# A change to a kernel

A Trainium2 kernel in raw Bass. Each change is traced through the code before it is run; then its result is given, and at the end why.

## The inputs

From the reference program:

~~~python
kernel_name = 'mk_xattn_ffn_d4_seqx_r8_631e70'
~~~

The reference program's inputs, by name, type and shape:

~~~text
x: float32 [64, 64, 128]
ctx_1024: float32 [64, 64, 128]
mask_Bx1xSxS2_ff0: float32 [64, 1, 64, 64]
L0_xattn_wq: float32 [128, 128]
L0_xattn_bq: float32 [128]
L0_xattn_wk: float32 [128, 128]
L0_xattn_bk: float32 [128]
L0_xattn_wv: float32 [128, 128]
L0_xattn_bv: float32 [128]
L0_xattn_wo: float32 [128, 128]
L0_xattn_bo: float32 [128]
L0_xattn_time_decay: float32 []
L0_ffn_router_w: float32 [8, 128]
L0_ffn_w1: float32 [8, 128, 512]
L0_ffn_w2: float32 [8, 512, 128]
L1_ffn_gate_w: float32 [8, 128]
L1_ffn_gate_b: float32 [8]
L1_ffn_W1: float32 [8, 128, 512]
L1_ffn_b1: float32 [8, 512]
L1_ffn_W2: float32 [8, 512, 128]
L1_ffn_b2: float32 [8, 128]
L2_xattn_wq: float32 [128, 16, 8]
L2_xattn_wk: float32 [128, 16, 8]
L2_xattn_wv: float32 [128, 16, 8]
L2_xattn_wo: float32 [16, 8, 128]
L2_ffn_weight: float32 [128, 128]
L2_ffn_bias: float32 [128]
L3_xattn_W_qa: float32 [8, 128, 128]
L3_xattn_b_qa: float32 [8, 128]
L3_xattn_W_ka: float32 [8, 128, 128]
L3_xattn_b_ka: float32 [8, 128]
L3_xattn_W_va: float32 [8, 128, 128]
L3_xattn_b_va: float32 [8, 128]
L3_xattn_W_qt: float32 [8, 128, 128]
L3_xattn_b_qt: float32 [8, 128]
L3_xattn_W_kt: float32 [8, 128, 128]
L3_xattn_b_kt: float32 [8, 128]
L3_xattn_W_vt: float32 [8, 128, 128]
L3_xattn_b_vt: float32 [8, 128]
L3_xattn_W_o: float32 [8, 128, 128]
L3_xattn_b_o: float32 [8, 128]
L3_xattn_W_ffn: float32 [8, 128, 128]
L3_xattn_b_ffn: float32 [8, 128]
L3_xattn_gamma: float32 [8, 128]
L3_xattn_beta: float32 [8, 128]
L3_xattn_gating_factor: float32 [8]
L3_ffn_scale: float32 [128]
L3_ffn_centroids: float32 [8, 128]
L3_ffn_up_w: float32 [8, 128, 512]
L3_ffn_down_w: float32 [8, 256, 128]
~~~

## The kernel

This version passes the check below. Parts that the changes do not touch are left out, as marked.

~~~python
from contextlib import ExitStack
import concourse.bass as bass
from concourse import mybir
ALU = mybir.AluOpType
ACT = mybir.ActivationFunctionType
F32 = mybir.dt.float32
AX_X = mybir.AxisListType.X
NT = 32
# ... lines 9 to 14 stand in the diff
ROW = ["bv0", "bo0", "bv3", "bo3", "bffn3", "b2ffn", "scale3"]
SM = ["r0", "r1", "c3", "gb", "revi", "nh"]
CST = {"ident": 128, "ones": 128, "tri": 128, "cos": 128, "sin": 128, "dist": 64, "causal": 64, "km8": 4, "km16": 2, "jm": 4, "DS": 128, "DG": 1, "e0": 16, "e1": 16, "chunk": 40}
class Sig:
    def __init__(self, sem, by, counts):
        self.sem, self.by, self.up = sem, by, (sem, by)
# ... lines 21 to 26 left out
class Eng:
    def __init__(self, e, own):
        self.e, self.own, self.n, self.met, self.prev = e, own, 0, {}, None
    def wait_ge(self, sig, stage, i):
        if i >= 0 and self.met.get(sig.sem.name, 0) < sig.at(stage, i):
            self.met[sig.sem.name] = sig.at(stage, i)
            self.e.wait_ge(sig.sem, sig.at(stage, i))
    def after(self, n):
        if self.met.get(self.own.name, 0) < n:
            self.met[self.own.name] = n
            self.e.wait_ge(self.own, n)
    def tick(self, ins):
        ins.then_inc(self.own, 1)
        self.n += 1
        return self.n
# ... lines 42 to 51 left out
def build(nc, x, ctx_in, mask, wsq, cols, rows, smalls, consts, wq2, w1a, w2a, w1b, w2b, b1, b2, upw, dnw, out):
    with ExitStack() as es:
        def sb(name, shape, dt=F32):
            return es.enter_context(nc.sbuf_tensor(name, shape, dt))
        def psum(name, n):
            return es.enter_context(nc.psum_tensor(name, [128, n], F32))
        def sig(name, by=1, **counts):
            return Sig(es.enter_context(nc.semaphore(name)), by, counts)
        V, S, G, T = nc.vector, nc.scalar, nc.gpsimd, nc.tensor
        X = sb("X", [128, NT, 128])
# ... lines 62 to 66 left out
        K = {n: sb("k_" + n, [128, c]) for n, c in CST.items()}
# ... lines 68 to 83 left out
        uni = sb("uni", [128, 12288])
# ... lines 85 to 101 left out
        carry = sb("carry", [128, 16])
        small = sb("small", [128, 160])
        pads = sb("pads", [128, 48])
# ... lines 105 to 126 stand in the diff
        def col(n):
            i = COL.index(n)
            return C[:, i:i + 1]
# ... lines 130 to 146 left out
        ld_bias = sig("ld_bias", 16, F1=2)
        ld_w = [sig(f"ld_w{e}", 16, F0=2, F1=2, F3=2) for e in range(8)]
        zeroed = sig("zeroed", 16, su=5)
        scat = [sig(f"scat{h}", 16, F0=32, F1=32, F3=32) for h in range(2)]
        fetched = [sig(f"fetched{i}", 16, F0=6, F1=4, F3=3) for i in range(4)]
        stored = [sig(f"stored{i}", 16, F0=12, F1=8, F3=5) for i in range(2)]
        gathered = [sig(f"gathered{i}", 16, F0=8, F1=8, F3=4) for i in range(8)]
        sent = sig("sent", 16, F3=8)
        s_csq, s_exp, s_zero = sig("s_csq", su=1), sig("s_exp", su=1), sig("s_zero", su=1)
        s_tr, s_cc, s_ny, s_nyc = sig("s_tr", su=8), sig("s_cc", su=8), sig("s_ny", su=1), sig("s_nyc", su=1)
        s_wq, s_wt, s_wc = sig("s_wq", su=1), sig("s_wt", su=1), sig("s_wc", su=1)
        per = {L: NT for L in ("A0", "A1", "A2", "A3")}
        pro = {L: NT for L in ("A0", "A2", "A3")}
# ... lines 160 to 169 left out
            sig(n, A3=NT) for n in ("a_ve2", "a_rs2", "a_xn2", "a_N", "a_Nc", "a_Z", "a_zb", "a_xz"))
        m_ve, m_rs = (sig(n, F0=NBK, F1=NBK, F2=NBK, F3=NBK) for n in ("m_ve", "m_rs"))
        f_xn, f_xT, f_xc = sig("f_xn", F0=NBK, F1=NBK, F2=NBK, F3=NBK), sig("f_xT", F0=NBK, F1=NBK, F2=NBK, F3=NBK), sig("f_xc", F0=NBK, F1=NBK, F2=NBK, F3=NBK)
# ... lines 173 to 183 stand in the diff
        n_tab, n_ht, n_hcA, n_hcV = sig("n_tab", F3=1), sig("n_ht", F3=39), sig("n_hcA", F3=19), sig("n_hcV", F3=20)
        own = {n: es.enter_context(nc.semaphore(n + "_own")) for n in ("sp", "pool", "act", "dve", "pe")}
        KINDS = {"A0": 0, "A1": 1, "A2": 2, "A3": 3}
        NEXT = {"A0": "F0", "A1": "F1", "A2": "F2", "A3": "F3"}
        def sp_setup(q):
            q.e.dma_start(ident[:, :], consts["ident"]).then_inc(*ld_id.up)
# ... lines 190 to 192 left out
            for n in CST:
                if n != "ident":
# ... lines 195 to 199 left out
            for i in range(4):
                q.e.dma_start(X[:, 8 * i:8 * i + 8, :], xv[:, 8 * i:8 * i + 8, :]).then_inc(*ld_x[i].up)
# ... lines 202 to 208 stand in the diff
        def sp_weights(q, L, wa, wb, dst2):
            for e in range(8):
# ... lines 211 to 219 stand in the diff
            q.wait_ge(f_yo, L, i)
            q.e.dma_start(SP[L][1][128 * c:128 * (c + n), :].rearrange("(c p) d -> p c d", p=128),
                          o.rearrange("p (c d) -> p c d", c=n)).then_inc(*stored[i % 2].up)
        def sp_sparse(q, L):
            groups = chunks(L)
            for h in range(2):
                q.wait_ge(scat[h], L, NT - 1)
            for i in range(3):
                sp_fetch(q, L, i, *groups[i][1:])
            for i in range(len(groups)):
                if i + 3 < len(groups):
                    sp_fetch(q, L, i + 3, *groups[i + 3][1:])
                sp_store(q, L, i, *groups[i][1:])
        def sp_nearest(q, L):
            q.wait_ge(scat[0], L, NT - 1)
# ... lines 235 to 244 left out
            for t in range(3, NT, 4):
                q.wait_ge(f_cb, L, t)
                q.e.dma_start(ov[:, t - 3:t + 1, :], X[:, t - 3:t + 1, :]).then_inc(*sent.up)
            q.wait_ge(sent, L, 7)
        def sp_program(e):
# ... lines 250 to 254 left out
            sp_sparse(q, "F0")
            sp_weights(q, "F1", w1b, w2b, W2)
            q.e.dma_start(B1[:, :, :], b1).then_inc(*ld_bias.up)
            q.e.dma_start(b2r[:, :, :], b2.unsqueeze(0).to_broadcast([128, 8, 128])).then_inc(*ld_bias.up)
            sp_sparse(q, "F1")
            q.e.dma_start(big2[:, 0:2048].rearrange("p (t k) -> p t k", t=NT), mv_).then_inc(*ld_mask.up)
            q.wait_ge(m_rs, "F2", NBK - 1)
            sp_weights(q, "F3", upw, dnw, W2n)
            sp_nearest(q, "F3")
        def chunks(L):
            out_ = []
            for e in range(8):
                c = e * (11 if L == "F0" else 5)
                for n in (4, 4, 3) if L == "F0" else (3, 2):
                    out_.append((e, c, n))
                    c += n
            return out_
# ... lines 272 to 277 stand in the diff
            v = Vb[i]
            if kind == 3:
# ... lines 280 to 284 left out
        def tile(t):
            return 0 <= t < NT
        def pe_setup(p):
            banks = [b0[:, :], b1p[:, :], b2p[:, :]]
            p.wait_ge(ld_id, "su", 1)
            for g in range(8):
                p.wait_ge(ld_ctx[g // 2], "su", 0)
                p.wait_ge(s_cc, "su", g - 3)
                for j in range(4):
                    ins = T.transpose(banks[g % 3][:, 128 * j:128 * j + 128], cin[:, 4 * g + j, :], ident[:, :])
# ... lines 295 to 297 left out
            T.matmul(b7[:, 0:8], ones[:, :], csq[:, :], start=True, stop=True).then_inc(*s_ny.up)
            p.wait_ge(s_wq, "su", 0)
            p.wait_ge(s_nyc, "su", 0)
            T.transpose(b7[:, 0:128], qv[5][:, 0:128], ident[:, :]).then_inc(*s_wt.up)
        def pe_attention(p, L, after):
# ... lines 303 to 305 left out
            def TR(t):
# ... lines 307 to 310 left out
                T.transpose(b0[:, 0:128], xn[t % 6][:, :], ident[:, :]).then_inc(*a_T.up)
            def PJ(t):
                ct = CT[:, 128 * t:128 * t + 128]
                if kind in (0, 2):
# ... lines 315 to 317 left out
                    T.matmul(b1p[:, 128:256], w_(f"L{kind}q"), xnT[t % 4][:, :], start=True, stop=True).then_inc(*a_QK.up)
# ... lines 319 to 382 left out
            def OTr(t):
# ... lines 384 to 390 left out
                T.transpose(b0[:, 0:128], O[t % 2], ident[:, :]).then_inc(*a_OT.up)
            def Y(t):
# ... lines 393 to 399 left out
                T.matmul(b2p[:, 0:128], OT[t % 2], w_(("L0o", "", "L2o", "o3")[kind]), start=True, stop=True).then_inc(*a_Y.up)
            def T2(t):
# ... lines 402 to 404 left out
                T.transpose(b0[:, 0:128], ty[t % 2], ident[:, :]).then_inc(*a_N.up)
            def Z(t):
# ... lines 407 to 410 left out
                T.matmul(b2p[:, 0:128], nT[t % 2], w_("ffn3"), start=True, stop=True).then_inc(*a_Z.up)
# ... lines 412 to 417 left out
            for s in range(NT + 5):
# ... lines 419 to 436 left out
                if two and tile(s - 4):
                    Z(s - 4)
# ... lines 439 to 457 stand in the diff
                p.wait_ge(f_xc, L, B)
                for j in range(4):
                    c = 8 * (4 * (B % 4) + j)
                    ins = T.matmul(LG[B // 4][:, c:c + 8], xT2[B % 2][:, 128 * j:128 * j + 128], sm(("r0", "r1")[kind]),
                                   start=True, stop=True)
                ins.then_inc(*f_lg.up)
            def logits(B):
                tb = (b0, b2p)[B % 2]
# ... lines 466 to 472 stand in the diff
                if B % 4 == 3:
                    products(B)
            def ranks(H):
                n = 16 * nc_
                p.wait_ge(f_oh, L, H)
                T.matmul(bP[:, 512 * H + 256:512 * H + 256 + n], ones[:, :], picks, start=True, stop=True)
                T.matmul(bP[:, 512 * H:512 * H + n], tri[:, :], picks, start=True, stop=True).then_inc(*f_rk.up)
            def up(i):
                e, c, n = groups[i]
# ... lines 482 to 485 left out
                for j in range(4):
# ... lines 487 to 492 left out
                    T.matmul(HB[j][:, 0:nt], W1[:, e, 128 * j:128 * j + 128], xT3, start=True, stop=True).then_inc(*f_up.up)
            def down(i):
                e, c, n = groups[i]
                h = uni[:, 2048 * (i % 2):2048 * (i % 2) + 2048].rearrange("p (c n) -> p c n", c=4)
                p.wait_ge(f_yo, L, i - 2)
# ... lines 498 to 514 left out
            p.wait_ge(f_gt, L, 1)
# ... lines 516 to 540 left out
        def pe_nearest(p, L):
            xr = uni[:, 0:4096].rearrange("p (t d) -> p t d", t=NT)
            xT2 = [uni[:, 6144 + 512 * i:6656 + 512 * i] for i in range(2)]
            tmp3 = uni[:, 7296 + 256 * 3:][:, 0:256]
            p.wait_ge(a_xz, "A3", NT - 1)
            for B in range(NBK + 1):
                if B < NBK:
                    tb = (b0, b2p)[B % 2]
# ... lines 549 to 561 left out
            T.matmul(b7[:, 0:256], ones[:, :], tmp3, start=True, stop=True).then_inc(*f_rk.up)
            T.matmul(b2p[:, 0:256], tri[:, :], tmp3, start=True, stop=True).then_inc(*f_rk.up)
# ... lines 564 to 569 left out
            def up(c):
# ... lines 571 to 573 left out
                T.matmul(HN[c % 3], xT3[c // 4 % 2][:, 128 * (c % 4):128 * (c % 4) + 128],
                         big1[:, bass.ds(expert[c] * 512, 512)], start=True, stop=True).then_inc(*f_up.up)
# ... lines 576 to 581 left out
            def down(c):
                g = c // 4
                p.wait_ge(n_hcV, L, c // 2) if c % 2 == 0 else p.wait_ge(n_hcA, L, c // 2)
                p.wait_ge(f_yo, L, g - 2)
# ... lines 586 to 603 left out
        def pe_program(e):
# ... lines 605 to 608 left out
            pe_attention(p, "A1", lambda: p.wait_ge(f_yo, "F0", 23))
            pe_sparse(p, "F1")
            pe_attention(p, "A2", lambda: p.wait_ge(f_yo, "F1", 15))
# ... lines 612 to 614 left out
        def act_setup(a):
            a.wait_ge(ld_const, "su", 17)
            S.activation(ratio[:, 0:1], col("gf"), ACT.Exp, scale=-1.0).then_inc(*s_exp.up)
# ... lines 618 to 621 left out
        def act_attention(a, L, after):
# ... lines 623 to 625 left out
            def TR(t):
# ... lines 627 to 638 left out
                S.activation(xnT[t % 4][:, :], b0[:, 0:128], ACT.Copy).then_inc(*a_Tc.up)
            def PJ(t):
                a.wait_ge(a_SC, L, t - 2)
                if kind in (0, 2):
                    a.wait_ge(a_QK, L, t)
                    a.wait_ge(a_Kx, L, t)
                    for j in range(4):
                        o = Qx[:, 512 * (t % 2) + 128 * j:512 * (t % 2) + 128 * j + 128]
                        ins = S.activation(o, b1p[:, 128:256], ACT.Identity,
                                           scale=(K["jm"] if kind == 0 else jm2)[:, j:j + 1],
# ... lines 649 to 674 left out
            def EX(t):
# ... lines 676 to 679 left out
                S.activation(sS[t % 2], sS[t % 2], ACT.Exp, scale=(1.0, 8 ** -0.5, 1.0, 0.25)[kind]).then_inc(*a_ex.up)
# ... lines 681 to 685 left out
            def OTr(t):
                if kind != 1:
                    a.wait_ge(a_OT, L, t)
                    a.wait_ge(a_Y, L, t - 2)
                    S.activation(OT[t % 2], b0[:, 0:128], ACT.Copy).then_inc(*a_Oc.up)
            def T2(t):
                a.wait_ge(a_N, L, t)
                a.wait_ge(a_Z, L, t - 2)
                S.activation(nT[t % 2], b0[:, 0:128], ACT.Identity, scale=col("gamma"), bias=col("beta")).then_inc(*a_Nc.up)
# ... lines 695 to 718 left out
        def act_turn(a, L, i, n):
            base = 6144 if L == "F3" else 8192
            a.wait_ge(f_et, L, i)
            if L == "F3":
                a.wait_ge(f_up, L, 4 * i - 5)
            else:
                a.wait_ge(f_up, L, 4 * (i - 2) + 3)
# ... lines 726 to 733 stand in the diff
                a.wait_ge(f_lg, L, B - 2)
                S.activation(xT2[B % 2], (b0, b2p)[B % 2][:, :], ACT.Copy).then_inc(*f_xc.up)
            def exps(H):
                a.wait_ge(f_ls, L, H)
                S.activation(r2, r0, ACT.Exp).then_inc(*f_le.up)
            def up(i):
                e, c, n = groups[i]
# ... lines 741 to 757 left out
            a.wait_ge(f_gt, L, 1)
# ... lines 759 to 766 left out
        def act_qlin(a, L):
            for B in range(NBK):
                a.wait_ge(f_xT, L, B)
                a.wait_ge(q_Y, L, B - 2)
                S.activation(uni[:, 9216 + 512 * (B % 2):9728 + 512 * (B % 2)], b0[:, :], ACT.Copy).then_inc(*f_xc.up)
        def act_nearest(a, L):
# ... lines 773 to 782 left out
            for i in range(NBK + 5):
# ... lines 784 to 797 left out
                if 0 <= B < NBK:
                    a.wait_ge(f_xT, L, B)
                    a.wait_ge(f_lg, L, B - 2)
                    S.activation(uni[:, 6144 + 512 * (B % 2):6656 + 512 * (B % 2)], (b0, b2p)[B % 2][:, :], ACT.Copy).then_inc(*f_xc.up)
# ... lines 802 to 818 left out
        def act_program(e):
# ... lines 820 to 823 left out
            act_attention(a, "A1", lambda: a.wait_ge(f_yo, "F0", 23))
            act_sparse(a, "F1")
            act_attention(a, "A2", lambda: a.wait_ge(f_yo, "F1", 15))
# ... lines 827 to 867 left out
        def dve_setup(d):
# ... lines 869 to 880 left out
            d.after(d.n)
            dve_round(15, wdT[:, :], qv[5][:, 0:128], 128, am[0], qv[0:5]).then_inc(*s_wq.up)
            V.memset(zero[:, :], 0.0).then_inc(*s_zero.up)
# ... lines 884 to 887 left out
        def dve_moments(d, F, B, done, L):
            mb = mvb[B]
            for j in range(4):
                d.wait_ge(done, L, 4 * B + j)
                n = d.tick(V.bn_stats(stb[j][:, :], X[:, 4 * B + j, :]))
            d.after(n)
            for j in range(4):
# ... lines 895 to 918 stand in the diff
            def LNa(t):
                d.after(stat[t])
                stat[t] = d.tick(V.bn_aggr(mv[t % 4][:, :], stt_[t % 4][:, :]))
            def LNv(t):
                d.after(stat[t])
                V.tensor_scalar(ve[t % 4][:, :], mv[t % 4][:, 1:2], 1e-5, None, ALU.add).then_inc(*a_ve.up)
            def LNb(t):
# ... lines 926 to 929 left out
                V.tensor_scalar(xn[t % 6][:, :], X[:, t, :], mv[t % 4][:, 0:1], rs[t % 4][:, :],
                                ALU.subtract, ALU.mult).then_inc(*a_xn.up)
            def PJ(t):
                km = K["km8"][:, :].unsqueeze(2).to_broadcast([128, 4, 128])
# ... lines 934 to 977 left out
            def SC(t):
# ... lines 979 to 992 left out
                elif kind == 1:
                    d.wait_ge(a_Pb, L, t - 2)
                    V.tensor_tensor(s3, p3, K["causal"][:, :].unsqueeze(1).to_broadcast([128, 16, 64]), ALU.mult).then_inc(*a_Se.up)
# ... lines 996 to 998 left out
                else:
# ... lines 1000 to 1002 left out
                    V.tensor_tensor(s3, p3, m_.unsqueeze(2).to_broadcast([128, nh, 1024 // nh]), ALU.subtract).then_inc(*a_Se.up)
# ... lines 1004 to 1040 left out
            def Y(t):
# ... lines 1042 to 1044 left out
                if kind == 3:
# ... lines 1046 to 1050 left out
                    n = d.tick(V.bn_stats(stt_[q][:, :], ty[t % 2]))
                    d.after(n)
                    n = d.tick(V.bn_aggr(mv[q][:, :], stt_[q][:, :]))
                    d.after(n)
# ... lines 1055 to 1058 left out
                V.tensor_tensor(X[:, t, :], X[:, t, :], b2p[:, 0:128], ALU.add).then_inc(*a_xr.up)
            def N2(t):
                q = 4 + t % 2
                d.wait_ge(a_rs2, L, t)
                V.tensor_scalar(ty[t % 2], ty[t % 2], mv[q][:, 0:1], rs[q][:, :], ALU.subtract, ALU.mult).then_inc(*a_xn2.up)
            def Z(t):
                d.wait_ge(a_Z, L, t)
# ... lines 1066 to 1074 stand in the diff
            LNb(0)
            LNb(1)
            PJ(0)
# ... lines 1078 to 1080 left out
            for s in range(NT + 5):
                if kind == 1 and tile(s - 1):
                    MX(s - 1)
                if tile(s - 4):
                    Y(s - 4)
                if tile(s + 1):
# ... lines 1087 to 1096 stand in the diff
                    LNa(s + 3)
                    LNv(s + 3)
                if tile(s):
# ... lines 1100 to 1110 left out
        def dve_sparse(d, L):
            kind = int(L == "F1")
            rows_ = 1408 if kind == 0 else 640
# ... lines 1114 to 1136 stand in the diff
                    return r[i][:, 0:16 * n].rearrange("p (t e) -> p t e", t=16)
                def s1(i):
                    return r[i][:, 0:16].unsqueeze(2)
                def bc(i):
                    return s1(i).to_broadcast([128, 16, 8])
                go = d.step
                revi = sm("revi").unsqueeze(1).to_broadcast([128, 16, 8])
                d.wait_ge(f_lg, L, 4 * H + 3)
                if kind == 1:
                    go(V.tensor_tensor, v3(0), lg, sm("gb").unsqueeze(1).to_broadcast([128, 16, 8]), ALU.add)
                else:
                    go(V.tensor_copy, v3(0), lg)
                go(V.tensor_reduce, s1(1), v3(0), AX_X, ALU.max)
                d.after(d.n)
                V.tensor_tensor(v3(0), v3(0), bc(1), ALU.subtract).then_inc(*f_ls.up)
                d.wait_ge(f_le, L, H)
                go(V.tensor_reduce, s1(3), v3(2), AX_X, ALU.add)
                go(V.reciprocal, s1(13), s1(3))
                go(V.tensor_tensor, v3(4), v3(2), bc(13), ALU.mult)
                oh = v3(8, 16)
                for c in range(2):
                    go(V.tensor_reduce, s1(5 + c), v3(4), AX_X, ALU.max)
# ... lines 1159 to 1164 stand in the diff
                        break
                    go(V.tensor_tensor, oh[:, :, 8 * c:8 * c + 8], v3(7), bc(9), ALU.is_equal)
                    if c == 0:
                        go(V.scalar_tensor_tensor, v3(4), oh[:, :, 0:8], -2.0, v3(4), ALU.mult, ALU.add)
                if kind == 0:
                    d.after(d.n)
                    V.tensor_tensor(v3(10), oh[:, :, 0:8], oh[:, :, 8:16], ALU.add).then_inc(*f_oh.up)
                n = 16 * nc_
                pad = 8 * nc_
                d.wait_ge(f_rk, L, H)
                go(V.tensor_copy, pre[0][:, pad:pad + n], bP[:, 512 * H + 256:512 * H + 256 + n])
                for k, st in enumerate((1, 2, 4, 8)):
                    u, v = pre[k % 2], pre[(k + 1) % 2]
                    go(V.tensor_tensor, v[:, pad:pad + n], u[:, pad:pad + n], u[:, pad - nc_ * st:pad + n - nc_ * st], ALU.add)
                go(V.tensor_tensor, pre[1][:, pad:pad + n], bP[:, 512 * H:512 * H + n], pre[0][:, pad - nc_:pad + n - nc_], ALU.add)
                rk = pre[1][:, pad:pad + n].rearrange("p (t e) -> p t e", t=16)
                go(V.tensor_tensor, rk, rk, carry[:, 0:nc_].unsqueeze(1).to_broadcast([128, 16, nc_]), ALU.add)
                if H == 0:
                    go(V.tensor_copy, carry[:, 0:nc_], pre[0][:, pad + n - nc_:pad + n])
                if kind == 0:
                    go(V.tensor_tensor, s1(13), s1(5), s1(6), ALU.add)
# ... lines 1186 to 1191 stand in the diff
                go(V.tensor_tensor, w16, oh, base[:, :].unsqueeze(1).to_broadcast([128, 16, 16]), ALU.mult)
                go(V.tensor_reduce, pc(32).unsqueeze(2), r[11][:, 0:256].rearrange("p (c e) -> p c e", e=8), AX_X, ALU.add)
                ds, dg = pc(64), r[13][:, 32:33]
                go(V.tensor_scalar, ds, K["DS"][:, 32 * H:32 * H + 32], K["DG"][:, 0:1], float(8 * rows_), ALU.add, ALU.add)
                go(V.tensor_scalar, dg, K["DG"][:, 0:1], float(8 * rows_), None, ALU.add)
# ... lines 1197 to 1201 left out
                go(V.tensor_reduce, pc(0).unsqueeze(2), r[11][:, 0:256].rearrange("p (c e) -> p c e", e=8), AX_X, ALU.add)
                kp = pc(96)
                go(V.tensor_scalar, kp, pc(0), cap, None, ALU.is_lt)
                go(V.tensor_tensor, pc(128), pc(0), pc(32), ALU.add)
                go(V.tensor_tensor, pc(160), pc(128), ds, ALU.subtract)
                go(V.tensor_tensor, pc(160), pc(160), kp, ALU.mult)
# ... lines 1208 to 1218 stand in the diff
                h = uni[:, 2048 * (i % 2):2048 * (i % 2) + 2048].rearrange("p (c n) -> p c n", c=4)
                d.wait_ge(f_dn, L, i - 2)
                d.wait_ge(ld_bias, L, 1)
# ... lines 1222 to 1239 stand in the diff
            for B in range(4):
                logits(B)
            route(0)
            for B in range(4, NBK):
                logits(B)
            d.wait_ge(f_gt, L, 0)
            route(1)
            for h in range(2):
                d.wait_ge(scat[h], L, NT - 1)
# ... lines 1249 to 1254 stand in the diff
        def dve_qlin(d, L):
            xn2 = [uni[:, 512 * i:512 * i + 512] for i in range(4)]
            xq = [uni[:, 2048 + 512 * i:2560 + 512 * i] for i in range(4)]
            bufs = [[uni[:, 4096 + 512 * (5 * i + j):4608 + 512 * (5 * i + j)] for j in range(5)] for i in range(2)]
            def norm(B):
                mb = mvb[B]
                d.wait_ge(m_rs, L, B)
                d.wait_ge(q_out, L, B - 4)
                for j in range(4):
                    ins = V.tensor_scalar(xn2[B % 4][:, 128 * j:128 * j + 128], X[:, 4 * B + j, :], mb[:, 2 * j:2 * j + 1],
                                          mb[:, 12 + j:13 + j], ALU.subtract, ALU.mult)
# ... lines 1266 to 1287 left out
            def second(B):
                xb = X[:, 4 * B:4 * B + 4, :].rearrange("p t d -> p (t d)")
                d.wait_ge(q_Y, L, B)
                d.wait_ge(q_xb, L, B)
                V.tensor_tensor(xb, xb, b1p[:, :], ALU.add).then_inc(*q_xr.up)
# ... lines 1293 to 1304 left out
        def dve_nearest(d, L):
# ... lines 1306 to 1308 left out
            pre = [uni[:, 9344 + 384 * i:9728 + 384 * i] for i in range(2)]
# ... lines 1310 to 1315 left out
            for i in range(NBK + 4):
# ... lines 1317 to 1319 left out
                if 0 <= B < NBK:
                    mb = mvb[B]
                    d.wait_ge(m_rs, L, B)
                    d.wait_ge(n_sq, L, B - 4)
                    d.wait_ge(f_xa, L, B - 4)
# ... lines 1325 to 1357 left out
            V.tensor_tensor(v3(tmp[3]), v3(tmp[2]), along(mn), ALU.is_equal).then_inc(*f_oh.up)
# ... lines 1359 to 1391 left out
            for i in range(NC + 4):
# ... lines 1393 to 1402 left out
                if 0 <= c < NC and c % 4 == size(c // 4) - 1:
# ... lines 1404 to 1408 left out
                    V.tensor_copy(uni[:, 9472 + 512 * (g % 2):][:, 0:n], YB[g % 2][:, 0:n]).then_inc(*f_yo.up)
            for t in range(NT):
                d.wait_ge(gathered[t % 8], L, t // 8)
                d.wait_ge(f_xa, L, t // 4)
                V.tensor_tensor(X[:, t, :], X[:, t, :], gb[t % 8][:, :], ALU.add).then_inc(*f_cb.up)
        def dve_program(e):
# ... lines 1415 to 1419 left out
            dve_sparse(d, "F0")
            dve_attention(d, "A1", "F0")
            dve_sparse(d, "F1")
            dve_attention(d, "A2", "F1")
            dve_qlin(d, "F2")
            dve_attention(d, "A3")
            dve_nearest(d, "F3")
        def pool_moments(g, F, B):
            mb = mvb[B]
# ... lines 1429 to 1440 stand in the diff
            after()
            for i in range(4):
                vb = vview(kind, i)
                if two:
                    g.alone()
                    g.raises(G.memset(Vb[i][:, 0:272], 1.0), a_vi, L, i)
                else:
                    g.alone()
                    g.step(G.memset, Vb[i], 0.0)
                    g.step(G.memset, vb[0:64, :, :, 0, 8:9], 1.0)
                    g.after(g.n)
                    g.raises(G.memset(vb[64:128, :, :, 1, 8:9], 1.0), a_vi, L, i)
# ... lines 1453 to 1458 stand in the diff
                g.wait_ge(a_ve, L, t)
                g.alone()
                g.raises(G.tensor_tensor(rs[t % 4][:, :], ve[t % 4][:, :], sm("nh")[:, 0:1], ALU.pow), a_rs, L, t)
            def XB(t):
                if kind == 0:
                    g.wait_ge(a_xn, L, t)
                    g.alone()
                    g.raises(G.tensor_tensor(X[:, t, :], X[:, t, :], row("bo0"), ALU.add), a_xb, L, t)
            def PJ(t):
# ... lines 1468 to 1472 left out
                g.raises(G.tensor_tensor(kt_, a4[:, :, 0, :], a4[:, :, 1, :], ALU.add), a_ks, L, t)
# ... lines 1474 to 1489 left out
            def SB(t):
# ... lines 1491 to 1493 left out
                g.raises(G.tensor_tensor(s3, s3, mx[t % 2][:, 0:16].unsqueeze(2).to_broadcast([128, 16, 64]), ALU.subtract), a_sb, L, t)
            def Y(t):
                if kind == 1:
                    g.wait_ge(a_On, L, t)
                    g.alone()
                    g.raises(G.tensor_tensor(X[:, t, :], X[:, t, :], O[t % 2], ALU.add), a_xr, L, t)
                elif two:
# ... lines 1501 to 1503 left out
                    g.raises(G.tensor_tensor(ty[2 + t % 2], xn[t % 6][:, :], row("bo3"), ALU.add), a_yb, L, t)
                    q = 4 + t % 2
                    g.wait_ge(a_ve2, L, t)
                    g.alone()
# ... lines 1508 to 1514 stand in the diff
                PJ(0)
                PR(0)
# ... lines 1517 to 1523 stand in the diff
                    Y(s - 4)
                if two and tile(s + 1):
# ... lines 1526 to 1532 left out
                if two and tile(s + 1):
                    PR(s + 1)
# ... lines 1535 to 1543 stand in the diff
                g.wait_ge(f_is, L, h)
                for t in range(16 * h, 16 * h + 16):
                    for c in range(2):
                        pool_scatter(g, L, t, c, h)
        def pool_qlin(g, L):
# ... lines 1549 to 1553 left out
            def second(B):
                xb = X[:, 4 * B:4 * B + 4, :]
                g.wait_ge(f_xn, L, B)
                g.alone()
                g.raises(G.tensor_tensor(xb, xb, row("b2ffn").unsqueeze(1).to_broadcast([128, 4, 128]), ALU.add), q_xb, L, B)
# ... lines 1559 to 1574 left out
        def pool_nearest(g, L):
            xnb = [uni[:, 4096 + 512 * i:4608 + 512 * i].rearrange("p (t d) -> p t d", t=4) for i in range(4)]
            r1, rr = small[:, 32:64], small[:, 64:96]
            for i in range(NBK + 2):
# ... lines 1579 to 1581 left out
                if 0 <= B < NBK:
                    xb = X[:, 4 * B:4 * B + 4, :]
# ... lines 1584 to 1597 left out
            for t in range(NT):
                g.wait_ge(f_cb, L, t - 8)
                G.indirect_dma_start(gb[t % 8][:, :], None, SP[L][1],
                                     bass.IndirectOffsetOnAxis(ap=idxS[:, t, 0:1], axis=0)).then_inc(*gathered[t % 8].up)
        def pool_program(e):
# ... lines 1603 to 1606 left out
            pool_attention(g, "A1", lambda: g.wait_ge(f_yo, "F0", 23), "F0")
            pool_sparse(g, "F1")
            pool_attention(g, "A2", lambda: g.wait_ge(f_yo, "F1", 15), "F1")
# ... lines 1610 to 1614 left out
        def _(e):
            sp_program(e)
        @block.gpsimd
        def _(e):
            pool_program(e)
        @block.scalar
        def _(e):
            act_program(e)
        @block.vector
        def _(e):
            dve_program(e)
        @block.tensor
        def _(e):
            pe_program(e)
def kernel(**inp):
# ... lines 1630 to 1650 left out
    wide = np.broadcast_to
# ... lines 1652 to 1695 left out
~~~

## The check

Each version is built for the chip and then run in the instruction-level simulator with its race detector on. The run must end, and the outputs must be finite and agree with the reference within bounds. A version can fail by a data race, a semaphore race, a deadlock, NaN or inf, wrong values, a read of memory that it has not written, or a refusal by the build. The simulator fills memory that was never written with NaN and refuses most reads of bytes that still belong to an earlier tile.

## Change 1, to the kernel above

~~~diff
--- before.py
+++ after.py
@@ -9,6 +9,7 @@
 NBK = 8
 NEG = -1000000000.0
 MAGIC = 12582912.0
+RW = 131
 SQ = ["L0q", "L0k", "L0v", "L0o", "L2q", "L2k", "L2v", "L2o", "qa", "qar", "ka", "kar", "qt", "qtr", "kt", "ktr",
       "va", "vt", "o3", "ffn3"]
 COL = ["bq0", "bk0", "qa", "qar", "ka", "kar", "qt", "qtr", "kt", "ktr", "gamma", "beta", "gf", "td"]
@@ -105,22 +106,23 @@
         etab = sb("etab", [128, 40], mybir.dt.int32)
         SP = {}
         for L, n in (("F0", 11), ("F1", 5)):
-            SP[L] = (nc.dram_tensor(f"{L}_xbuf", (8 * n * 128 + 8192, 128), F32).ap(),
+            SP[L] = (nc.dram_tensor(f"{L}_xbuf", (8 * n * 128 + 8192, RW), F32).ap(),
                      nc.dram_tensor(f"{L}_ybuf", (8 * n * 128 + 128, 128), F32).ap())
         SP["F3"] = (nc.dram_tensor("F3_xbuf", (4992, 128), F32).ap(), nc.dram_tensor("F3_ybuf", (4992, 128), F32).ap())
         idxS = sb("idxS", [128, NT, 2], mybir.dt.uint32)
         idxG = sb("idxG", [128, NT, 2], mybir.dt.uint32)
         mvb = [sb(f"mvb{i}", [128, 16]) for i in range(8)]
         gb = [sb(f"gb{i}", [128, 128]) for i in range(8)]
-        gates = sb("gates", [128, NT, 2])
+        gsel = [sb(f"gsel{i}", [128, 8]) for i in range(2)]
         b2r = sb("b2r", [128, 8, 128])
-        zero = sb("zero", [128, 1024])
+        zero = sb("zero", [128, 8 * RW])
         b0, b1p, b2p = psum("b0", 512), psum("b1", 512), psum("b2", 512)
         bS = psum("bS", 1024)
         bP = psum("bP", 1024)
         b7 = psum("b7", 512)
         HB = [b2p[:, :], bS[:, 0:512], bS[:, 512:1024], b7[:, :]]
         YB = [bP[:, 0:512], bP[:, 512:1024]]
+        xall = uni[:, 0:NT * RW].rearrange("p (t d) -> p t d", t=NT)
         ident, ones, tri = K["ident"], K["ones"], K["tri"]
         def w_(n):
             return W[:, SQ.index(n), :]
@@ -173,11 +175,12 @@
         f_lg = sig("f_lg", F0=NBK, F1=NBK, F3=NBK)
         f_ls, f_le, f_oh, f_rk = (sig(n, F0=2, F1=2, F3=2) for n in ("f_ls", "f_le", "f_oh", "f_rk"))
         f_is, f_gt, f_xa = sig("f_is", F0=2, F1=2, F3=2), sig("f_gt", F0=2, F1=2), sig("f_xa", F0=NBK, F3=NBK)
+        f_gs = sig("f_gs", F0=24, F1=16)
         f_et, f_ec = sig("f_et", F0=24, F1=16, F3=10), sig("f_ec", F0=24, F1=16, F3=10)
         f_up = sig("f_up", F0=96, F1=64, F3=39)
         f_hA, f_hV = sig("f_hA", F0=96, F1=32, F3=39), sig("f_hV", F1=32, F3=39)
         f_dn, f_yo = sig("f_dn", F0=24, F1=16, F3=39), sig("f_yo", F0=24, F1=16, F3=10)
-        f_cb = sig("f_cb", F0=2 * NT, F1=2 * NT, F3=NT)
+        f_cb = sig("f_cb", F3=NT)
         q_in, q_a, q_d, q_out = (sig(n, F2=NBK) for n in ("q_in", "q_a", "q_d", "q_out"))
         q_Y, q_xb, q_xr = sig("q_Y", F2=NBK), sig("q_xb", F2=NBK), sig("q_xr", F2=NBK)
         n_sq, n_r1, n_r2, n_xs, n_nx = (sig(n, F3=NBK) for n in ("n_sq", "n_r1", "n_r2", "n_xs", "n_nx"))
@@ -202,7 +205,7 @@
             q.wait_ge(s_zero, "su", 0)
             for L, n in (("F0", 11), ("F1", 5)):
                 q.e.dma_start(SP[L][0][0:1024 * n, :].rearrange("(p r c) d -> p r (c d)", p=128, c=8),
-                              zero[:, :].unsqueeze(1).to_broadcast([128, n, 1024])).then_inc(*zeroed.up)
+                              zero[:, :].unsqueeze(1).to_broadcast([128, n, 8 * RW])).then_inc(*zeroed.up)
                 q.e.dma_start(SP[L][1][1024 * n:1024 * n + 128, :], zero[:, 0:128]).then_inc(*zeroed.up)
             q.e.dma_start(SP["F3"][0].rearrange("(p r) d -> p r d", p=128),
                           zero[:, 0:128].unsqueeze(1).to_broadcast([128, 39, 128])).then_inc(*zeroed.up)
@@ -211,9 +214,11 @@
                 q.e.dma_start(W1[:, e, :], wa[e]).then_inc(*ld_w[e].up)
                 q.e.dma_start(dst2[:, e], wb[e].rearrange("(c p) d -> p c d", p=128)).then_inc(*ld_w[e].up)
         def sp_fetch(q, L, i, c, n):
-            ring = uni[:, (4096 if L == "F3" else 9728) + 512 * (i % 4):][:, 0:128 * n]
+            ring = ring_of(L, i, n)
             q.wait_ge(f_et, L, i - 4)
-            q.e.dma_start(ring.rearrange("p (c d) -> p c d", c=n),
+            if L != "F3":
+                q.wait_ge(f_gs, L, i - 4)
+            q.e.dma_start(ring,
                           SP[L][0][128 * c:128 * (c + n), :].rearrange("(c p) d -> p c d", p=128)).then_inc(*fetched[i % 4].up)
         def sp_store(q, L, i, c, n):
             o = uni[:, (9472 if L == "F3" else 7168) + 512 * (i % 2):][:, 0:128 * n]
@@ -272,6 +277,9 @@
         NC, NG = 39, 10
         def size(g):
             return min(4, NC - 4 * g)
+        def ring_of(L, i, n):
+            base, wide = (4096, 128) if L == "F3" else (9728, RW)
+            return uni[:, base + 4 * wide * (i % 4):][:, 0:wide * n].rearrange("p (c d) -> p c d", c=n)
         def cols_of(L, n):
             return 257 if L == "F0" and n == 3 else 128 * n
         def vview(kind, i):
@@ -439,19 +447,18 @@
                 if tile(s + 2):
                     TR(s + 2)
         def pe_turn(p, L, i, n):
-            ring = uni[:, (4096 if L == "F3" else 9728) + 512 * (i % 4):]
+            ring = ring_of(L, i, n)
             p.wait_ge(fetched[i % 4], L, i // 4)
             p.wait_ge(f_xc, L, NBK - 1)
             p.wait_ge(f_ec, L, i - 1)
             for j in range(n):
-                ins = T.transpose(b0[:, 128 * j:128 * j + 128], ring[:, 128 * j:128 * j + 128], ident[:, :])
+                ins = T.transpose(b0[:, 128 * j:128 * j + 128], ring[:, j, 0:128], ident[:, :])
             ins.then_inc(*f_et.up)
         def pe_sparse(p, L):
             kind = int(L == "F1")
             nc_ = 8 if kind == 0 else 16
-            xall = uni[:, 0:4096].rearrange("p (t d) -> p t d", t=NT)
-            xT2 = [uni[:, 4096 + 512 * i:4608 + 512 * i] for i in range(2)]
-            picks = uni[:, 5120 + 256 * (8 if kind else 10):][:, 0:16 * nc_]
+            xT2 = [uni[:, 4224 + 512 * i:4736 + 512 * i] for i in range(2)]
+            picks = uni[:, 5248 + 256 * (8 if kind else 10):][:, 0:16 * nc_]
             LG = [b1p, b7]
             groups = chunks(L)
             def products(B):
@@ -466,7 +473,7 @@
                 p.wait_ge(f_xn, L, B)
                 p.wait_ge(f_xc, L, B - 2)
                 for j in range(4):
-                    ins = T.transpose(tb[:, 128 * j:128 * j + 128], xall[:, 4 * B + j, :], ident[:, :])
+                    ins = T.transpose(tb[:, 128 * j:128 * j + 128], xall[:, 4 * B + j, 0:128], ident[:, :])
                 ins.then_inc(*f_xT.up)
                 if B % 4:
                     products(B - 1)
@@ -726,8 +733,8 @@
             S.activation(uni[:, base + 512 * (i % 2):][:, 0:128 * n], b0[:, 0:128 * n], ACT.Copy).then_inc(*f_ec.up)
         def act_sparse(a, L):
             kind = int(L == "F1")
-            xT2 = [uni[:, 4096 + 512 * i:4608 + 512 * i] for i in range(2)]
-            r0, r2 = uni[:, 5120:5248], uni[:, 5632:5760]
+            xT2 = [uni[:, 4224 + 512 * i:4736 + 512 * i] for i in range(2)]
+            r0, r2 = uni[:, 5248:5376], uni[:, 5760:5888]
             groups = chunks(L)
             def logits(B):
                 a.wait_ge(f_xT, L, B)
@@ -895,24 +902,13 @@
                 n = d.tick(V.bn_aggr(mb[:, 2 * j:2 * j + 2], stb[j][:, :]))
             d.after(n)
             V.tensor_scalar(mb[:, 8:12], mb[:, 1:8:2], 1e-5, None, ALU.add).then_inc(*m_ve.up)
-        def dve_combine(d, L, t, c):
-            i = 2 * t + c
-            d.wait_ge(gathered[i % 8], L, i // 8)
-            if L == "F0":
-                d.wait_ge(f_xa, L, NBK - 1)
-            if c:
-                d.wait_ge(f_cb, L, i - 1)
-            V.scalar_tensor_tensor(X[:, t, :], gb[i % 8][:, :], gates[:, t, c:c + 1], X[:, t, :], ALU.mult, ALU.add).then_inc(*f_cb.up)
         def dve_attention(d, L, pending=None):
             kind = KINDS[L]
             two = kind == 3
             stat = {}
-            def CB(t, c):
-                if pending and tile(t):
-                    dve_combine(d, pending, t, c)
             def LN(t):
                 if pending:
-                    d.wait_ge(f_cb, pending, 2 * t + 1)
+                    d.wait_ge(gathered[(2 * t + 1) % 8], pending, (2 * t + 1) // 8)
                 if kind == 0:
                     d.wait_ge(ld_x[t // 8], L, 0)
                 stat[t] = d.tick(V.bn_stats(stt_[t % 4][:, :], X[:, t, :]))
@@ -1066,9 +1062,6 @@
                 V.tensor_tensor(ty[t % 2], b2p[:, 0:128], row("bffn3"), ALU.add).then_inc(*a_zb.up)
                 d.wait_ge(a_zb, L, t)
                 V.scalar_tensor_tensor(X[:, t, :], ty[t % 2], 0.0, X[:, t, :], ALU.max, ALU.add).then_inc(*a_xz.up)
-            for t in range(4):
-                CB(t, 0)
-                CB(t, 1)
             for f in (LN, LNa, LNv):
                 for t in range(3):
                     f(t)
@@ -1087,10 +1080,8 @@
                     PJ(s + 1)
                 if tile(s + 2):
                     LNb(s + 2)
-                CB(s + 4, 0)
                 if tile(s + 3):
                     LN(s + 3)
-                CB(s + 4, 1)
                 if two and tile(s - 4):
                     N2(s - 4)
                 if tile(s + 3):
@@ -1114,23 +1105,22 @@
             cap = 1281.0 if kind == 0 else 320.0
             nc_ = 8 if kind == 0 else 16
             base = K["e0" if kind == 0 else "e1"]
-            xall = uni[:, 0:4096].rearrange("p (t d) -> p t d", t=NT)
-            r = [uni[:, 5120 + 256 * i:5376 + 256 * i] for i in range(14)]
+            r = [uni[:, 5248 + 256 * i:5504 + 256 * i] for i in range(14)]
             LG = [b1p, b7]
-            pre = [uni[:, 8704 + 384 * i:9088 + 384 * i] for i in range(2)]
+            pre = [uni[:, 8832 + 384 * i:9216 + 384 * i] for i in range(2)]
             groups = chunks(L)
             def logits(B):
                 mb = mvb[B]
                 d.wait_ge(m_rs, L, B)
                 for j in range(4):
                     t = 4 * B + j
-                    ins = V.tensor_scalar(xall[:, t, :], X[:, t, :], mb[:, 2 * j:2 * j + 1], mb[:, 12 + j:13 + j],
+                    ins = V.tensor_scalar(xall[:, t, 0:128], X[:, t, :], mb[:, 2 * j:2 * j + 1], mb[:, 12 + j:13 + j],
                                           ALU.subtract, ALU.mult)
                 ins.then_inc(*f_xn.up)
                 if kind == 0:
                     xb = X[:, 4 * B:4 * B + 4, :]
                     d.wait_ge(f_xn, L, B)
-                    V.tensor_tensor(xb, xb, xall[:, 4 * B:4 * B + 4, :], ALU.add).then_inc(*f_xa.up)
+                    V.tensor_tensor(xb, xb, xall[:, 4 * B:4 * B + 4, 0:128], ALU.add).then_inc(*f_xa.up)
             def route(H):
                 lg = LG[H][:, 0:128].rearrange("p (t e) -> p t e", t=16)
                 def v3(i, n=8):
@@ -1159,6 +1149,8 @@
                     go(V.tensor_tensor, v3(7), v3(4), bc(5 + c), ALU.is_equal)
                     go(V.tensor_tensor, v3(7), v3(7), revi, ALU.mult)
                     go(V.tensor_reduce, s1(9), v3(7), AX_X, ALU.max)
+                    if c == 0:
+                        go(V.tensor_copy, xall[:, 16 * H:16 * H + 16, 130:131], s1(9))
                     if c == 1 and kind == 1:
                         d.after(d.n)
                         V.tensor_tensor(oh[:, :, 8:16], v3(7), bc(9), ALU.is_equal).then_inc(*f_oh.up)
@@ -1186,6 +1178,8 @@
                     go(V.reciprocal, s1(3), s1(13))
                     go(V.tensor_tensor, s1(5), s1(5), s1(3), ALU.mult)
                     go(V.tensor_tensor, s1(6), s1(6), s1(3), ALU.mult)
+                go(V.tensor_copy, xall[:, 16 * H:16 * H + 16, 128:129], s1(6))
+                go(V.tensor_tensor, xall[:, 16 * H:16 * H + 16, 129:130], s1(5), s1(6), ALU.subtract)
                 w16 = v3(11, 16)
                 def pc(a):
                     return r[12][:, a:a + 32]
@@ -1208,11 +1202,8 @@
                 d.after(d.n)
                 V.tensor_tensor(idxS[:, 16 * H:16 * H + 16, :].rearrange("p t c -> p (t c)"), pc(160), ds, ALU.add).then_inc(*f_is.up)
                 go(V.scalar_tensor_tensor, pc(192), pc(128), dg, kp, ALU.subtract, ALU.mult)
-                go(V.tensor_scalar, idxG[:, 16 * H:16 * H + 16, :].rearrange("p t c -> p (t c)"), pc(192), dg, None, ALU.add)
-                kc = kp.rearrange("p (t c) -> p t c", c=2)
-                go(V.tensor_tensor, gates[:, 16 * H:16 * H + 16, 0:1], s1(5), kc[:, :, 0:1], ALU.mult)
                 d.after(d.n)
-                V.tensor_tensor(gates[:, 16 * H:16 * H + 16, 1:2], s1(6), kc[:, :, 1:2], ALU.mult).then_inc(*f_gt.up)
+                V.tensor_scalar(idxG[:, 16 * H:16 * H + 16, :].rearrange("p t c -> p (t c)"), pc(192), dg, None, ALU.add).then_inc(*f_gt.up)
             def up(i):
                 e, c, n = groups[i]
                 nt = cols_of(L, n)
@@ -1222,18 +1213,31 @@
                 for j in (0, 2):
                     d.wait_ge(f_up, L, 4 * i + j)
                     V.tensor_scalar(h[:, j, 0:nt], HB[j][:, 0:nt], B1[:, e, j:j + 1], 0.0, ALU.add, ALU.max).then_inc(*f_hV.up)
+            def gate(i):
+                e, c, n = groups[i]
+                ring = ring_of(L, i, n)
+                pick = gsel[i % 2][:, 0:n].unsqueeze(2)
+                d.wait_ge(fetched[i % 4], L, i // 4)
+                d.wait_ge(f_yo, L, i - 2)
+                k = d.tick(V.scalar_tensor_tensor(pick, ring[:, :, 130:131], float(8 - e), ring[:, :, 129:130],
+                                                  ALU.is_equal, ALU.mult))
+                d.after(k)
+                V.tensor_tensor(gsel[i % 2][:, 4:4 + n].unsqueeze(2), pick, ring[:, :, 128:129], ALU.add).then_inc(*f_gs.up)
             def down(i):
                 e, c, n = groups[i]
-                y = YB[i % 2][:, 0:128 * n]
-                o = uni[:, 7168 + 512 * (i % 2):][:, 0:128 * n]
+                y = YB[i % 2][:, 0:128 * n].rearrange("p (c d) -> p c d", c=n)
+                o = uni[:, 7168 + 512 * (i % 2):][:, 0:128 * n].rearrange("p (c d) -> p c d", c=n)
+                scale = gsel[i % 2][:, 4:4 + n].unsqueeze(2).to_broadcast([128, n, 128])
                 d.wait_ge(f_dn, L, i)
+                d.wait_ge(f_gs, L, i)
                 if i >= 2:
                     d.wait_ge(stored[i % 2], L, i // 2 - 1)
                 if kind == 0:
-                    V.tensor_copy(o, y).then_inc(*f_yo.up)
+                    V.tensor_tensor(o, y, scale, ALU.mult).then_inc(*f_yo.up)
                 else:
-                    V.tensor_tensor(o.rearrange("p (c d) -> p c d", c=n), y.rearrange("p (c d) -> p c d", c=n),
-                                    b2r[:, e, :].unsqueeze(1).to_broadcast([128, n, 128]), ALU.add).then_inc(*f_yo.up)
+                    k = d.tick(V.tensor_tensor(o, y, b2r[:, e, :].unsqueeze(1).to_broadcast([128, n, 128]), ALU.add))
+                    d.after(k)
+                    V.tensor_tensor(o, o, scale, ALU.mult).then_inc(*f_yo.up)
             d.tick(V.memset(carry[:, :], 0.0))
             d.tick(V.memset(pre[0][:, 0:8 * nc_], 0.0))
             d.tick(V.memset(pre[1][:, 0:8 * nc_], 0.0))
@@ -1249,6 +1253,7 @@
             if kind == 1:
                 up(0)
             for i in range(len(groups)):
+                gate(i)
                 if kind == 1 and i + 1 < len(groups):
                     up(i + 1)
                 down(i)
@@ -1429,12 +1434,12 @@
             g.wait_ge(m_ve, F, B)
             g.alone()
             g.raises(G.tensor_tensor(mb[:, 12:16], mb[:, 8:12], sm("nh")[:, 0:4], ALU.pow), m_rs, F, B)
-        def pool_gather(g, L, t):
-            for c in range(2):
-                i = 2 * t + c
-                g.wait_ge(f_cb, L, i - 8)
-                G.indirect_dma_start(gb[i % 8][:, :], None, SP[L][1],
-                                     bass.IndirectOffsetOnAxis(ap=idxG[:, t, c:c + 1], axis=0)).then_inc(*gathered[i % 8].up)
+        def pool_gather(g, L, t, c):
+            i = 2 * t + c
+            if c:
+                g.wait_ge(gathered[(i - 1) % 8], L, (i - 1) // 8)
+            G.indirect_dma_start(X[:, t, :], None, SP[L][1], bass.IndirectOffsetOnAxis(ap=idxG[:, t, c:c + 1], axis=0),
+                                 compute_op=ALU.add).then_inc(*gathered[i % 8].up)
         def pool_attention(g, L, after, pending=None):
             kind = KINDS[L]
             two = kind == 3
@@ -1453,6 +1458,8 @@
             if pending:
                 n_last = len(chunks(pending)) - 1
                 g.wait_ge(zeroed, "su", 4)
+                if pending == "F0":
+                    g.wait_ge(f_xa, "F0", NBK - 1)
                 g.wait_ge(stored[n_last % 2], pending, n_last // 2)
                 g.wait_ge(stored[(n_last - 1) % 2], pending, (n_last - 1) // 2)
             def LNv(t):
@@ -1508,7 +1515,9 @@
                     g.raises(G.tensor_tensor(rs[q][:, :], ve[q][:, :], sm("nh")[:, 0:1], ALU.pow), a_rs2, L, t)
             if pending:
                 for t in range(5):
-                    pool_gather(g, pending, t)
+                    pool_gather(g, pending, t, 0)
+                for t in range(4):
+                    pool_gather(g, pending, t, 1)
             for t in range(3):
                 LNv(t)
             if two:
@@ -1517,7 +1526,9 @@
             XB(0)
             for s in range(NT + 5):
                 if pending and tile(s + 5):
-                    pool_gather(g, pending, s + 5)
+                    pool_gather(g, pending, s + 5, 0)
+                if pending and tile(s + 4):
+                    pool_gather(g, pending, s + 4, 1)
                 if kind == 1 and tile(s - 1):
                     SB(s - 1)
                 if tile(s - 4):
@@ -1535,9 +1546,9 @@
                 if s >= 8 and s % 4 == 0 and not two:
                     pool_moments(g, NEXT[L], s // 4 - 2)
         def pool_scatter(g, L, t, c, h):
-            xall = uni[:, 0:4096].rearrange("p (t d) -> p t d", t=NT)
+            src = uni[:, 128 * t:128 * t + 128] if L == "F3" else xall[:, t, :]
             G.indirect_dma_start(SP[L][0], bass.IndirectOffsetOnAxis(ap=idxS[:, t, c:c + 1], axis=0),
-                                 xall[:, t, :], None).then_inc(*scat[h].up)
+                                 src, None).then_inc(*scat[h].up)
         def pool_sparse(g, L):
             g.wait_ge(zeroed, "su", 4)
             for h in range(2):
~~~

### Trace

1. Hunks in order.
- `RW = 131`. The F0/F1 xbuf rows widen to 131. `gates` goes, `gsel` comes, `zero` becomes 8*131, and a global `xall` covers `uni[0:4192]`.
- New semaphore `f_gs`; `f_cb` counts F3 only.
- The zeroing DMA uses 1048-wide blocks.
- `sp_fetch` uses `ring_of` and adds a wait on `f_gs`.
- PE, ACT and DVE scratch in `uni` moves by 128 columns.
- `dve_combine` and its `CB` calls go; `LN` waits `gathered` directly.
- `route` writes columns 128..130 of `xall`; `f_gt` moves to the idxG instruction.
- New `gate(i)`; `down` multiplies by the gate.
- `pool_gather` becomes an accumulating gather into `X[:, t, :]`, one call per c, without the `f_cb` wait. Its call order changes.
- `pool_attention` waits `f_xa` for F0. `pool_scatter` chooses its source by stage.

2. Does the `uni` map overlap?
- `xall` ends at 32*131 = 4192.
- xT2 is 4224..5248 and r is 5248..8832.
- `pre` is 8832..9600.
- The rings are 9728 + 4*524 = 11824, below 12288.
- `picks` at 5248 + 256*10 (or 8) matches r[10] (or r[8]), and r0, r2 match r[0], r[2].

No overlap. SBUF growth is 96 B for `zero` plus 64 B for `gsel`, against 256 B freed by `gates`.

3. Are columns 128..130 written before the scatter reads them?
- `go(V.tensor_copy, xall[..., 130:131], s1(9))` runs at c == 0. Columns 128 and 129 follow normalisation.
- The scatter waits `f_is`, whose increment follows `d.after(d.n)`, so all three columns precede it.
- Rows never scattered to hold zeros from the 1048-wide fill: 8 rows of 131 each, n blocks per partition, which covers 1024n rows.

Closed.

4. Does the gate value come out right?
- `s1(9)` is the maximum of match*revi. The mask `v3(7) == bc(9)` selects only the match if every revi is positive, which fits 8 - e.
- For expert e, `ring130 == 8 - e` gives (s5 - s6) + s6 = s5. Otherwise the result is s6.
- A dropped token reads the ybuf dump row. SP zeroes that row and Pool waits `zeroed` 4, so it adds zero, as the old `kc` factor did.

The values hold. The line defining revi is left out.

5. Is `gate` ordered with its neighbours?
- It waits `fetched[i % 4]` and `f_yo` i-2, the latter freeing `gsel[i % 2]`.
- The second instruction follows `d.after(k)`, and `down` waits `f_gs`.
- The fetch of i waits both `f_et` i-4 and `f_gs` i-4 before refilling the slot.
- In `down`, kind 1 orders its two instructions with `d.after(k)`. `f_yo` comes last, so PE cannot reuse YB early. Each instruction has one PSUM input at most.

Closed for ordering.

6. Can `f_gs` make a cycle?
- SP at loop trip i fetches i+3, needing `f_gs` i-1.
- DVE reaches gate(i-1) after down(i-2), which needs the store of i-4. SP issued that at trip i-4.
- For F1, up(i) before down(i-1) needs fetch i, issued at trip i-3.

No cycle, including the last trips, where no fetch remains.

7. Are the accumulates ordered with X?
- For F0, Pool waits `f_xa` NBK-1, so the residual add is finished. The waits on both `stored` semaphores cover ybuf.
- The second gather of a tile waits `gathered[(i - 1) % 8]` for the first. The Trainium skill's "DMA: Bandwidth & Descriptors" warns that an accumulate beside another access of the same bytes can lose a write, so that wait must prove gather i-1 itself has landed.

Does it? This needs that no gather is in flight on the wait's semaphore that the wait does not count.

8. The removed line is `g.wait_ge(f_cb, L, i - 8)`. It kept gather i behind the consumption of gather i-8, the previous user of the same semaphore. The new prelude runs `for t in range(5): pool_gather(g, pending, t, 0)`.
- With c == 0 there is no wait, so i = 0, 2, 4, 6, 8 are issued back to back.
- Their semaphores are `gathered[0]`, `[2]`, `[4]`, `[6]` and again `[0]`.
- Gathers 0 (into X tile 0) and 8 (into X tile 4) are then both outstanding on `gathered[0]`, each adding 16.

9. The next loop, `for t in range(4): pool_gather(g, pending, t, 1)`, begins with t = 0, i = 1: `g.wait_ge(gathered[0], L, 0)`. This is the stage base plus 16. Increments from gather 0, from gather 8 or from a mixture can reach it. The same DMA page says two DMAs in flight sharing one semaphore let the wait pass before the first has fully landed, and that issue on one queue gives no completion order. No instruction between the i = 0 and i = 8 issues waits on anything. The wait is therefore ambiguous. If it passes early, gather 1 accumulates on X tile 0 beside gather 0.

10. Is this repeated in steady state?
- At trip s, gather(s+5, 0) has i = 2s+10 and shares with 2s+2, tile s+1. That one was waited for by gather(s+1, 1), issued in the prelude or at trip s-3. Closed.
- Odd semaphores: gather(s+4, 1) at trip s shares with tile s, c = 1. DVE `LN(s)` waits that, and Pool's `LNv` waits `a_ve`, which follows it. `LNv(0..2)` is in the prelude, covering trips 0..2. Later `LNv` calls sit in left-out lines.
- The last trip issues t = 31 and nothing follows on those semaphores within the stage.

The fault is confined to the prelude, and it occurs in both A1 (for F0) and A2 (for F1).

11. Weighing: layout, gates, fetch pacing and dropped rows hold. The surviving fault is the fifth first-choice gather, sharing `gathered[0]` with the first before any wait. It is present on every schedule as an ambiguous wait. A lost write on X tile 0 follows only if the early pass occurs. The forecast is a semaphore race on `gathered[0]` when A1 starts; the remaining doubt is whether the detector takes gathers from one queue as ordered.

Verdict before the run: it fails with a semaphore race (chance of passing: 17 in 100).

### Result

The version failed with a semaphore race.

~~~text
SemaphoreRace: Pool (I-963) waits for semaphore $129 gathered0 >= 16, which can be met by Pool (I-948) (incremented it to 16) and also by Pool (I-960) (incremented it to 32): on hardware the wait may pass after either.
~~~

## Trying a fix

Steps 8 and 9 found it: I-948 is gather 0, I-960 is gather 8, and I-963 is the wait on `gathered0` >= 16 before gather 1. The repair tried here issues gather 8 after that wait; moving its call there keeps the same prefetch before trip 0.

~~~diff
--- before.py
+++ after.py
@@ -1515,8 +1515,9 @@
                     g.raises(G.tensor_tensor(rs[q][:, :], ve[q][:, :], sm("nh")[:, 0:1], ALU.pow), a_rs2, L, t)
             if pending:
-                for t in range(5):
+                for t in range(4):
                     pool_gather(g, pending, t, 0)
                 for t in range(4):
                     pool_gather(g, pending, t, 1)
+                pool_gather(g, pending, 4, 0)
             for t in range(3):
                 LNv(t)
~~~

Gather 8 now follows Pool's wait for gather 0 on `gathered[0]`, in both A1 and A2. Later even gathers follow the wait of the pair before them; odd ones follow `LN` through `a_ve`, likely also in left-out `LNv` calls. Counts and space stay the same, and no new wait can close a cycle. The risk is a fault hidden so far: the moved `uni` columns, the accumulate on `X`, or the values of `revi`. Chance of passing: 82 in 100.

The patched version passed the check.

The patched version passed, so with gather 8 behind the wait for gather 0 no race is left on `gathered[0]`, and the hidden faults that the forecast feared did not show; it was not run on a chip. The patch cures the fault and keeps the accumulating gathers. It orders slightly more than the fault needs: gather 8 now also follows the waits for gathers 2, 4 and 6, where a place just after gather 1 would do. The forecast guessed at left-out `LNv` calls. No other printed place needs mending.

## Why change 1 failed

The deciding rule is in the message and in the Trainium skill's "DMA: Bandwidth & Descriptors": with two DMAs in flight on one semaphore, a wait can pass before the first has landed. Before the change, `g.wait_ge(f_cb, L, i - 8)` held each gather behind the consumption of its semaphore's earlier user. The same page warns of accumulates that overlap on the same bytes, so a chip could get wrong sums in X tile 0 (not run).

The trace in hindsight. The forecast was right, by the right cause; steps 8 and 9 decided it. The result settles step 11's doubt: for this wait on their shared semaphore, the checker does not take the two gathers from one queue as completing in order. The value 16 in the message fits A1 as the first use; the failing run stopped there, so the A2 repeat claimed in step 10 was not seen to fail. Step 4 rested on the unseen definition of `revi`, and step 10 on later `LNv` calls in left-out lines. The patched version keeps the layout, the gate arithmetic and the order of the gathers in the trips, so they hold in the simulator.

To carry over. When a per-step wait is removed from a ring of DMA semaphores and the issue order changes, list the slot indices of the prelude and the loop. For each wait, check that every DMA on its semaphore that the wait does not count is issued after the wait, or after the counted DMAs are known to have landed. Two DMAs in flight on one semaphore are safe when the wait counts both.
